# Re-timed stages of the last attention layer, plus reordered start-up loads, low-half work and layer-2 to layer-3 staging

A Trainium2 kernel in raw Bass, reviewed for correctness before it was run.

## The reference

~~~python
import numpy as np
import jax
import jax.numpy as jnp
def _softmax(x, axis=-1):
    return jax.nn.softmax(x, axis=axis)
def _gelu(x):
    return jax.nn.gelu(x, approximate=True)
def _silu(x):
    return jax.nn.silu(x)
def _sigmoid(x):
    return jax.nn.sigmoid(x)
def _layernorm(x, axis=-1, eps=1e-05):
    m = jnp.mean(x, axis=axis, keepdims=True)
    v = jnp.var(x, axis=axis, keepdims=True)
    return (x - m) / jnp.sqrt(v + eps)
def _scatter_add(tgt, idx, src, axis=0):
    return tgt.at[idx].add(src)
def _segment_sum(src, seg, n):
    return jax.ops.segment_sum(src, seg, n)
kernel_name = 'mk_adj_resnorm_d4_adj_r2_d1d8d0'
def setup_inputs(seed: int=0):
    np.random.seed(seed)
    _w = jnp.asarray
    def _rec_inputs():
        import jax
        import jax.numpy as jnp
        _gk = jax.random.key(seed)
        x = -9.806e-05 + 1 * jax.random.normal(jax.random.fold_in(_gk, 1), (16, 512, 64), jnp.float32)
        _a = jax.random.bernoulli(jax.random.fold_in(_gk, 2), 0.015625, (512, 512))
        _a = jnp.logical_or(_a, jnp.eye(512, dtype=bool))
        _af = _a.astype(jnp.float32)
        _af = _af * jax.random.uniform(jax.random.fold_in(_gk, 3), (512, 512), jnp.float32, 0.05, 1)
        adj = _af
        return (x, adj)
    x, adj = _rec_inputs()
    def _L0_gnn_setup():
        import jax, jax.numpy as jnp
        import numpy as np
        MAX_STEPS = 3
        key = jax.random.key(seed)
        ks = jax.random.split(key, 7)
        B, N, D = (1, 4096, 64)
        return {'causal_vars': jax.random.normal(ks[0], (B, N, D), dtype=jnp.float32), 'adj_matrix': jax.random.uniform(ks[1], (N, N), dtype=jnp.float32), 'intervention_value': jax.random.normal(ks[2], (B, D), dtype=jnp.float32), 'W1': jax.random.normal(ks[3], (D, 2 * D), dtype=jnp.float32) * (1.0 / np.sqrt(2 * D)), 'b1': jax.random.normal(ks[4], (D,), dtype=jnp.float32) * 0.01, 'W2': jax.random.normal(ks[5], (D, D), dtype=jnp.float32) * (1.0 / np.sqrt(D)), 'b2': jax.random.normal(ks[6], (D,), dtype=jnp.float32) * 0.01, 'intervention_idx': 0}
    _L0_gnn_all = _L0_gnn_setup()
    _L0_gnn_in = {k: v for k, v in _L0_gnn_all.items() if k in ('intervention_value', 'W1', 'b1', 'W2', 'b2')}
    del _L0_gnn_all
    def _L1_gnn_setup():
        import jax, jax.numpy as jnp
        import numpy as np
        NEG_INF = -1e+16
        def gat_layer(x, graph, W, b):
            h = x @ W
            s = jnp.einsum('bnd,bmd->bnm', h, h) * graph
            s = jnp.where(s == 0.0, NEG_INF, s)
            a = jax.nn.softmax(s, axis=2)
            return jnp.einsum('bnm,bmd->bnd', a, h) + b
        key = jax.random.key(seed)
        k1, k2, k3, k4, k5, k6 = jax.random.split(key, 6)
        B, N, C_IN, HID, HEADS, C_OUT = (16, 512, 64, 128, 8, 64)
        flow_x = jax.random.normal(k1, (B, N, C_IN), dtype=jnp.float32)
        graph = jax.random.randint(k2, (N, N), 0, 2).astype(jnp.float32)
        Wh = jax.random.normal(k3, (HEADS, C_IN, HID), dtype=jnp.float32)
        bh = jax.random.normal(k4, (HEADS, HID), dtype=jnp.float32)
        W_out = jax.random.normal(k5, (HID * HEADS, C_OUT), dtype=jnp.float32)
        b_out = jax.random.normal(k6, (C_OUT,), dtype=jnp.float32)
        return {'flow_x': flow_x, 'graph': graph, 'Wh': Wh, 'bh': bh, 'W_out': W_out, 'b_out': b_out}
    _L1_gnn_all = _L1_gnn_setup()
    _L1_gnn_in = {k: v for k, v in _L1_gnn_all.items() if k in ('Wh', 'bh', 'W_out', 'b_out')}
    del _L1_gnn_all
    def _L2_gnn_setup():
        import jax, jax.numpy as jnp
        import numpy as np
        key = jax.random.key(seed)
        k1, k2, k3 = jax.random.split(key, 3)
        B, N, D = (4, 4096, 64)
        X = jax.random.normal(k1, (B, N, D), dtype=jnp.float32)
        A = jax.random.uniform(k2, (N, N), dtype=jnp.float32)
        W = jax.random.truncated_normal(k3, -2.0, 2.0, (D, D), dtype=jnp.float32) * 0.05
        return {'X': X, 'A': A, 'W': W}
    _L2_gnn_all = _L2_gnn_setup()
    _L2_gnn_in = {k: v for k, v in _L2_gnn_all.items() if k in ('W',)}
    del _L2_gnn_all
    def _L3_gnn_setup():
        import jax, jax.numpy as jnp
        import numpy as np
        ALPHA = 0.2
        key = jax.random.key(seed)
        k1, k2, k3, k4 = jax.random.split(key, 4)
        B, N, Din, Dout = (8, 1024, 64, 64)
        x = jax.random.normal(k1, (B, N, Din), dtype=jnp.float32)
        adj = (jax.random.uniform(k2, (N, N)) < 0.05).astype(jnp.float32)
        lim_w = float(np.sqrt(6.0 / (Din + Dout)))
        weight = jax.random.uniform(k3, (Din, Dout), dtype=jnp.float32, minval=-lim_w, maxval=lim_w)
        lim_a = float(np.sqrt(6.0 / (2 * Dout + 1)))
        a = jax.random.uniform(k4, (2 * Dout, 1), dtype=jnp.float32, minval=-lim_a, maxval=lim_a)
        bias = jnp.zeros((Dout,), dtype=jnp.float32)
        return {'x': x, 'adj': adj, 'weight': weight, 'a': a, 'bias': bias}
    _L3_gnn_all = _L3_gnn_setup()
    _L3_gnn_in = {k: v for k, v in _L3_gnn_all.items() if k in ('weight', 'a', 'bias')}
    del _L3_gnn_all
    return {'x': x, 'adj': adj, 'L0_gnn_intervention_value': _L0_gnn_in['intervention_value'], 'L0_gnn_W1': _L0_gnn_in['W1'], 'L0_gnn_b1': _L0_gnn_in['b1'], 'L0_gnn_W2': _L0_gnn_in['W2'], 'L0_gnn_b2': _L0_gnn_in['b2'], 'L1_gnn_Wh': _L1_gnn_in['Wh'], 'L1_gnn_bh': _L1_gnn_in['bh'], 'L1_gnn_W_out': _L1_gnn_in['W_out'], 'L1_gnn_b_out': _L1_gnn_in['b_out'], 'L2_gnn_W': _L2_gnn_in['W'], 'L3_gnn_weight': _L3_gnn_in['weight'], 'L3_gnn_a': _L3_gnn_in['a'], 'L3_gnn_bias': _L3_gnn_in['bias']}
def reference(x, adj, L0_gnn_intervention_value, L0_gnn_W1, L0_gnn_b1, L0_gnn_W2, L0_gnn_b2, L1_gnn_Wh, L1_gnn_bh, L1_gnn_W_out, L1_gnn_b_out, L2_gnn_W, L3_gnn_weight, L3_gnn_a, L3_gnn_bias):
    import jax
    import jax.numpy as jnp
    def _L0_gnn_ref(causal_vars, adj_matrix, intervention_value, W1, b1, W2, b2, intervention_idx):
        import jax, jax.numpy as jnp
        import numpy as np
        MAX_STEPS = 3
        v = causal_vars.at[:, intervention_idx].set(intervention_value)
        for _ in range(MAX_STEPS):
            effects = jnp.einsum('nm,bmd->bnd', adj_matrix, v)
            h = jnp.concatenate([v, effects], axis=-1)
            h = jax.nn.relu(jnp.einsum('bnk,dk->bnd', h, W1) + b1)
            v = jnp.einsum('bnk,dk->bnd', h, W2) + b2
        return v
    def _L1_gnn_ref(flow_x, graph, Wh, bh, W_out, b_out):
        import jax, jax.numpy as jnp
        import numpy as np
        NEG_INF = -1e+16
        def gat_layer(x, graph, W, b):
            h = x @ W
            s = jnp.einsum('bnd,bmd->bnm', h, h) * graph
            s = jnp.where(s == 0.0, NEG_INF, s)
            a = jax.nn.softmax(s, axis=2)
            return jnp.einsum('bnm,bmd->bnd', a, h) + b
        heads = jax.vmap(lambda W, b: gat_layer(flow_x, graph, W, b))(Wh, bh)
        H, B, N, D = heads.shape
        cat = jnp.moveaxis(heads, 0, 2).reshape(B, N, H * D)
        x = jax.nn.leaky_relu(cat, negative_slope=0.01)
        out = gat_layer(x, graph, W_out, b_out)
        return jax.nn.leaky_relu(out, negative_slope=0.01)
    def _L2_gnn_ref(X, A, W):
        import jax, jax.numpy as jnp
        import numpy as np
        n = A.shape[0]
        A_td = A + jnp.eye(n, dtype=A.dtype)
        deg = jnp.sum(A_td, axis=1)
        dinv = jax.lax.rsqrt(deg)
        A_hat = dinv[:, None] * A_td * dinv[None, :]
        H = jnp.einsum('bmd,nm->bnd', X, A_hat)
        X_p = jnp.einsum('bnd,kd->bnk', H, W)
        return X_p
    def _L3_gnn_ref(x, adj, weight, a, bias):
        import jax, jax.numpy as jnp
        import numpy as np
        ALPHA = 0.2
        N = adj.shape[0]
        adj = adj.at[jnp.diag_indices(N)].set(1.0)
        h = jnp.einsum('bni,io->bno', x, weight)
        D = h.shape[-1]
        e_src = h @ a[:D, 0]
        e_dst = h @ a[D:, 0]
        e = jax.nn.leaky_relu(e_src[:, :, None] + e_dst[:, None, :], negative_slope=ALPHA)
        e = adj[None, :, :] * e
        attention = jax.nn.softmax(e, axis=-1)
        h_prime = jnp.einsum('bij,bjd->bid', attention, h)
        return h_prime + bias
    x = _layernorm(x + _L0_gnn_ref(x, adj, L0_gnn_intervention_value, L0_gnn_W1, L0_gnn_b1, L0_gnn_W2, L0_gnn_b2, 0), axis=-1)
    x = _layernorm(x + _L1_gnn_ref(x, adj, L1_gnn_Wh, L1_gnn_bh, L1_gnn_W_out, L1_gnn_b_out), axis=-1)
    x = _layernorm(x + _L2_gnn_ref(x, adj, L2_gnn_W), axis=-1)
    x = _layernorm(x + _L3_gnn_ref(x, adj, L3_gnn_weight, L3_gnn_a, L3_gnn_bias), axis=-1)
    return x
_drawn_inputs = setup_inputs
def setup_inputs(seed=0):
    import zlib
    import numpy as np
    out = dict(_drawn_inputs(seed))
    spreads = {'L3_gnn_bias': (0.0, 0.1)}
    factors = {'L0_gnn_intervention_value': 5.617,
     'L0_gnn_b1': 5.249,
     'L1_gnn_b_out': 7.919,
     'L3_gnn_a': 8.0}
    for name, (base, spread) in spreads.items():
        noise = np.random.default_rng([zlib.crc32(name.encode()), seed]).standard_normal(out[name].shape)
        drawn = base * np.exp(spread * noise) if base else spread * noise
        out[name] = jnp.asarray(drawn.astype(out[name].dtype))
    for name, factor in factors.items():
        out[name] = (out[name] * factor).astype(out[name].dtype)
    return out
~~~

## The kernel before

This version passed the check below.

Parts that the change does not touch are left out, as marked.

~~~python
from contextlib import ExitStack
import concourse.bass as bass
from concourse import mybir
ALU = mybir.AluOpType
ACT = mybir.ActivationFunctionType
AX = mybir.AxisListType
F32 = mybir.dt.float32
F32R = mybir.dt.float32r
I32 = mybir.dt.int32
P = 128
B = 16
N = 512
D = 64
T = N // P
HEADS = 8
HID = 128
LN_EPS = 1e-5
CHUNKS = 4
SLOTS = 4
LAG = 3
LOWEST = -3.0e38
def value_wait(engine, semaphore, value):
# ... lines 23 to 26 left out
def gnn_stack_program(nc, x, adj, iv, W1, b1, W2, b2, Wh, bh, Wo, bo, W_l2, W_l3, a_l3, bias_l3, out):
    with ExitStack() as ctx:
        def sb(name, shape, dt=F32):
            return ctx.enter_context(nc.sbuf_tensor(name, shape, dt))
        def sem(name):
            return ctx.enter_context(nc.semaphore(name))
        X = sb("X", [P, T, B * D])
        G = sb("G", [P, B * T * D])
        V = G[:, :].rearrange("p (t c) -> p t c", t=T)
        XT = sb("XT", [P, B * N], F32R)
        A = sb("A", [P, T, N])
# ... lines 38 to 63 left out
        GR = T * B
# ... lines 65 to 91 left out
        AT = pT[:, 0, :, :]
# ... lines 93 to 109 left out
        banks = [ctx.enter_context(nc.psum_tensor(f"bank{i}", [P, N], F32)) for i in range(8)]
# ... lines 111 to 164 left out
        CB = B // CHUNKS
        STEPS = 3
# ... lines 167 to 225 left out
        def wm_raw_pair(i):
            return wm_raw[:, :, :].rearrange("p h k -> p (h k)")[:, bass.ds(i // B * (4 * HID), 4 * HID)]
        def batch_of(ph, i, unit_in_pair):
            carry, u = divmod(unit_in_pair, 2)
            return (i + carry) % B if ph.kind == "heads" else 2 * (i + carry) + u
        block = ctx.enter_context(nc.Block())
        @block.sync
        def _(sp):
# ... lines 234 to 248 left out
            for t in range(T):
                sp.dma_start(X[:, t, :].rearrange("p (b d) -> p b d", b=B),
                             x[:, t * P:(t + 1) * P, :].rearrange("b p d -> p b d")).then_inc(s_x, 16)
            pairs = B * HEADS // 2
            def load_biases(i):
                if exists(i, pairs):
                    value_wait(sp, heads.hb, 2 * i)
                    sp.dma_start(bb_pair[:, :, :], bh[bass.ds(i // B * 2, 2), :].rearrange("(a u) o -> a (u o)", a=1)
                                 .to_broadcast([P, 2 * HID])).then_inc(s_bb, 16)
            def load_projection(i, u):
                if exists(i, pairs):
# ... lines 260 to 272 left out
            for c in range(CHUNKS):
                sp.wait_ge(s_normed, 3 * CHUNKS + c + 1)
                for t in range(T):
                    sp.dma_start(out[c * CB:(c + 1) * CB, t * P:(t + 1) * P, :].rearrange("b p d -> p b d"),
                                 x_chunk(c)[:, t, :].rearrange("p (b d) -> p b d", b=CB)).then_inc(s_out, 16)
            sp.wait_ge(s_out, 16 * T * CHUNKS)
        @block.gpsimd
        def _(pool):
# ... lines 281 to 288 left out
            for i in range(B // 2 // SLOTS):
                for s in range(SLOTS):
# ... lines 291 to 295 left out
                    pool.tensor_tensor(v_lo[s][:, :, :], vs, v_hi[s][:, :, :].bitcast(F32),
                                       ALU.subtract).then_inc(s_l0_stage[s], 1)
            pool.wait_ge(s_wts, 16 * N_WTS)
            pool.tensor_copy(W3_hi[:, :, :], W3_sb[:, :, :]).then_inc(s_w3, 1)
            pool.wait_ge(s_w3, 1)
            pool.tensor_tensor(W3_lo[:, :, :], W3_sb[:, :, :], W3_hi[:, :, :].bitcast(F32),
                               ALU.subtract).then_inc(s_w3, 1)
            def attention(ph):
                def body(i, p):
                    for k in range(8):
# ... lines 306 to 308 left out
                        if exists(n, ph.tiles):
                            value_wait(pool, ph.mx, n + 1)
                            value_wait(pool, ph.E if ph.kind == "last" else ph.P, n - 3)
                            after_wait()
                            slot = slice(k % 4, k % 4 + 1)
# ... lines 314 to 323 left out
                        if t == 1 and ph.kind == "heads" and exists(q, ph.units):
                            value_wait(pool, ph.hb_hi, q + 1)
                            after_wait()
                            pool.tensor_tensor(hb_lo[:, 2 * p:2 * p + 2, 2 * u:2 * u + 2, :],
                                               hb_heads[:, 2 * p:2 * p + 2, 2 * u:2 * u + 2, :],
                                               hb_hi[:, 2 * p:2 * p + 2, 2 * u:2 * u + 2, :].bitcast(F32),
                                               ALU.subtract).then_inc(ph.hb_lo, 1)
                        if t == 2 and ph.kind != "last" and exists(q + 1, ph.units):
                            value_wait(pool, ph.hr, q + 2)
                            after_wait()
                            pool.tensor_tensor(hl[0:ph.k, other, :], hf[0:ph.k, other, :],
                                               hr[0:ph.k, other, :].bitcast(F32), ALU.subtract).then_inc(ph.hl, 1)
                        if t == 2 and ph.kind == "outer" and exists(q + 2, ph.units):
                            value_wait(pool, ph.h_pe, q + 2)
# ... lines 338 to 340 left out
                        if t == 3 and u == 0 and ph.kind == "heads" and exists(i + 1, ph.units // 2):
                            value_wait(pool, ph.wm_hi, i + 2)
                            after_wait()
                            pool.tensor_tensor(wm_lo[1 - p][:, :, :].rearrange("p k o -> p (k o)"),
                                               wm_raw_pair(i + 1),
                                               wm_hi[1 - p][:, :, :].rearrange("p k o -> p (k o)").bitcast(F32),
                                               ALU.subtract).then_inc(ph.wm, 1)
                if ph.kind == "outer":
                    pool.wait_ge(heads.G, heads.units)
                iterations(pool, ph.units, body)
            def low_half_x(j):
                def body(i):
                    for s in range(4):
                        value_wait(pool, s_xt_hi[j], 4 * i + s + 1)
                        after_wait()
                        pool.tensor_tensor(x_st[s][:, :, 1, :], X[:, :, bass.ds((4 * i + s) * D, D)],
                                           x_st[s][:, :, 0, :].bitcast(F32), ALU.subtract).then_inc(s_xt_st[j], 1)
                body(0)
                if j == 0:
# ... lines 360 to 364 left out
                    for t in range(T):
                        pool.wait_ge(s_at2_hi, t + 1)
                        pool.tensor_tensor(AT_lo[:, t, :], AT[:, t, :], AT_hi[:, t, :].bitcast(F32),
                                           ALU.subtract).then_inc(s_at2_lo, 1)
                with pool.Fori(1, B // 4) as i:
                    body(i)
# ... lines 371 to 373 left out
            for i in range(B // 2 // SLOTS):
                for s in range(SLOTS):
                    pool.wait_ge(s_l2_hi[s], i + 1)
                    pool.tensor_tensor(v_lo[s][:, :, :], v_st[s][:, :, :], v_hi[s][:, :, :].bitcast(F32),
                                       ALU.subtract).then_inc(s_l2_stage[s], 1)
            pool.wait_ge(s_deg, 1)
            for t in range(T):
                nc.gpsimd.affine_select(out=A[:, t, :], in_=A[:, t, :], compare_op=ALU.not_equal, fill=1.0,
                                        base=t * P, pattern=[[-1, N]], channel_multiplier=1).then_inc(s_a1, 1)
            low_half_x(1)
            attention(last)
        @block.scalar
        def _(act):
            for j, w in enumerate((W1[:, 0:D], W1[:, D:2 * D], W2, W_l2)):
                act.dma_start(w_dup[:, j, :, :], w.unsqueeze(1).to_broadcast([D, 2, D])).then_inc(s_w0, 16)
            for c in range(2):
                act.dma_start(b1_col[c * D:(c + 1) * D, :], b1.rearrange("(p a) -> p a", a=1)).then_inc(s_w0, 16)
                act.dma_start(b2_col[c * D:(c + 1) * D, :], b2.rearrange("(p a) -> p a", a=1)).then_inc(s_w0, 16)
            for c in range(2):
                for u in range(2):
                    act.dma_start(wm_raw[c * D:(c + 1) * D, :, u * HID:(u + 1) * HID],
                                  Wh.rearrange("(h u) i o -> u i h o", u=2)[u]).then_inc(s_wraw, 16)
            for mt in range(T):
                act.wait_ge(s_at_pe, mt + 1)
                nc.scalar.copy(AT[:, mt, :], banks[mt][:, :]).then_inc(s_at, 1)
                nc.scalar.copy(AT_hi[:, mt, :], banks[mt][:, :]).then_inc(s_at_hi, 1)
            for h in range(2):
                act.wait_ge(s_whT_pe, h + 1)
                nc.scalar.copy(whT[:, h, :], banks[5 + h][:, :]).then_inc(s_whT, 1)
            act.wait_ge(s_iv, 16)
            for s in range(SLOTS):
                act.copy(v_hi[s][:, :, :], V[:, :, s * 2 * D:(s + 1) * 2 * D]).then_inc(s_l0_sthi[s], 1)
            def square(j, c):
                act.wait_ge(s_centered, j * CHUNKS + c + 1)
                act.activation(squares(c), x_chunk(c), ACT.Square).then_inc(s_squared, 1)
            def take_root(j, c):
                act.wait_ge(s_var, j * CHUNKS + c + 1)
                act.activation(root[:, c * T * CB:(c + 1) * T * CB], vare[:, c * T * CB:(c + 1) * T * CB],
                               ACT.Sqrt).then_inc(s_root, 1)
            def evacuate_x(j, b):
                act.wait_ge(s_xt_pe[j], b + 1)
                act.copy(XT[:, b * N:(b + 1) * N], banks[b % 4][:, :]).then_inc(s_xt[j], 1)
            def high_half_x(j, c):
                act.wait_ge(s_normed, 2 * j * CHUNKS + c + 1)
                for b in range(c * CB, (c + 1) * CB):
                    if b >= 4:
# ... lines 420 to 456 left out
            for t in range(T):
                act.wait_ge(s_at2, t + 1)
                act.copy(AT_hi[:, t, :], AT[:, t, :]).then_inc(s_at2_hi, 1)
            def attention(ph):
                kd = ph.k
                def body(i, p):
                    for k in range(8):
                        u, t = k // T, k % T
                        q, n = 2 * i + u, 8 * i + k
                        other = (u + 1) % 2
                        if t == 3 and ph.kind == "heads" and exists(q - 2, ph.units):
                            value_wait(act, ph.AV, q - 1)
                            value_wait(act, ph.z, q - 2)
                            act.activation(rel[:, :], banks[6 + u][:, :], ACT.Relu, scale=0.99).then_inc(ph.rel, 1)
                        if ph.kind == "last" and exists(n, ph.tiles):
                            value_wait(act, ph.es, q + 1)
                            value_wait(act, ph.lr, n - 1)
                            act.activation(t1[:, k % 2, :], banks[u][:, :], ACT.Identity,
                                           bias=es[:, u, t, 0:1]).then_inc(ph.t1, 1)
                        if t == 2 and exists(q + 1, ph.units):
                            value_wait(act, ph.h_pe, q + 2)
                            act.copy(hf[0:kd, other, :], banks[4][0:kd, :]).then_inc(ph.hf, 1)
                            if ph.kind != "last":
                                act.copy(hr[0:kd, other, :], banks[4][0:kd, :]).then_inc(ph.hr, 1)
                        if exists(n - LAG, ph.tiles):
                            kp = (k - LAG) % 8
                            value_wait(act, ph.T, n - LAG + 1)
                            value_wait(act, ph.AV, (q if t >= LAG else q - 1) - 1)
                            tiles = banks[2 + kp % 2][:, :].rearrange("p (m c) -> p m c", m=T)
                            if ph.kind == "heads" and kp % T >= 2:
# ... lines 487 to 492 left out
                        if t == 1 and ph.kind == "heads" and exists(q, ph.units):
                            value_wait(act, ph.hb, q + 1)
                            act.copy(hb_hi[:, 2 * p:2 * p + 2, 2 * u:2 * u + 2, :],
                                     hb_heads[:, 2 * p:2 * p + 2, 2 * u:2 * u + 2, :]).then_inc(ph.hb_hi, 1)
                        if t == 0 and u == 1 and ph.kind == "heads" and exists(i + 1, ph.units // 2):
                            value_wait(act, ph.hn_pe, 2 * i + 2)
                            act.copy(xs[:, :], XT[:, bass.ds((i + 1) % B * N, N)]).then_inc(ph.xs, 1)
                        if t == 3 and u == 0 and ph.kind == "heads" and exists(i + 1, ph.units // 2):
                            value_wait(act, ph.hn_pe, 2 * i)
                            act.copy(wm_hi[1 - p][:, :, :].rearrange("p k o -> p (k o)"), wm_raw_pair(i + 1))\
                               .then_inc(ph.wm_hi, 1)
                        if ph.kind == "last":
                            if exists(n - 1, ph.tiles):
                                kp = (k - 1) % 8
                                value_wait(act, ph.neg, n)
                                value_wait(act, ph.T, n - 4)
                                value_wait(act, ph.rec, (q if t >= 1 else q - 1) - 1)
                                act.activation(pr[:, kp % 4, :], sc[:, kp % 4, :], ACT.Exp,
                                               bias=ng[:, kp % 4:kp % 4 + 1],
# ... lines 512 to 538 left out
            high_half_x(0, 2)
            high_half_x(0, 3)
            for b in range(B - 4, B):
                evacuate_x(0, b)
            attention(heads)
            attention(outer)
            layernorm(1)
            for i in range(B // 2 // SLOTS):
                for s in range(SLOTS):
                    evacuate_product(i, s)
                if i + 1 < B // 2 // SLOTS:
                    for s in range(SLOTS):
                        high_half_values(i + 1, s)
                for c in range(2 * i, 2 * i + 2):
                    square(2, c)
                for c in range(2 * i, 2 * i + 2):
                    take_root(2, c)
            for c in range(CHUNKS):
                high_half_x(1, c)
            for b in range(B - 4, B):
                evacuate_x(1, b)
            attention(last)
            layernorm(3)
        @block.tensor
        def _(pe):
            def transpose(to, of, parts=P):
                return pe.transpose(to, of, ident[0:parts, 0:parts])
            pe.wait_ge(s_id, 1)
            pe.wait_ge(s_adj, 16 * T)
            for mt in range(T):
                for t in range(T):
                    mm = transpose(banks[mt][:, t * P:(t + 1) * P], A[:, t, mt * P:(mt + 1) * P])
                mm.then_inc(s_at_pe, 1)
            pe.wait_ge(s_wraw, 16 * 4)
            for h in range(HEADS):
                mm = transpose(banks[5 + h // 4][:, h % 4 * P:(h % 4 + 1) * P],
# ... lines 575 to 589 left out
            pe.wait_ge(s_m, 2)
            pe.wait_ge(s_at_hi, T)
            pe.wait_ge(s_at_lo, T)
            def split_product(bank, s):
                for m in range(T):
# ... lines 595 to 638 left out
            def attention(ph):
# ... lines 640 to 644 left out
                def body(i, p):
                    for k in range(8):
# ... lines 647 to 649 left out
                        if ph.kind != "last" and exists(n, ph.tiles):
# ... lines 651 to 654 left out
                            if ph.kind == "heads":
                                xt = XT[:, bass.ds(batch_of(ph, i, u) * N, N)]
                                pe.matmul(banks[k % 2][:, :], high, xt, start=True, stop=False)
                                pe.matmul(banks[k % 2][:, :], low, xt, start=False, stop=True).then_inc(ph.S, 1)
                            else:
                                pe.matmul(banks[k % 2][:, :], high, hr[0:kd, u, :], start=True, stop=False)
                                pe.matmul(banks[k % 2][:, :], high, hl[0:kd, u, :], start=False, stop=False)
                                pe.matmul(banks[k % 2][:, :], low, hr[0:kd, u, :], start=False, stop=True)\
                                  .then_inc(ph.S, 1)
                        if t == 3 and ph.kind == "last" and exists(q + 1, ph.units):
                            value_wait(pe, ph.hf, q + 2)
                            value_wait(pe, ph.es, q + 1)
                            value_wait(pe, ph.t1, 4 * q)
                            for m in range(T):
                                pe.matmul(banks[5][:, 2 * m:2 * m + 2], hf[0:D, other, m * P:(m + 1) * P],
                                          a_src[:, :], start=True, stop=True)
                            pe.matmul(banks[other][:, :], a_dst_bc[:, :], hf[0:D, other, :],
                                      start=True, stop=True).then_inc(ph.es_pe, 1)
                        if exists(n - LAG, ph.tiles):
                            kp = (k - LAG) % 8
                            value_wait(pe, ph.E if ph.kind == "last" else ph.P, n - LAG + 1)
                            value_wait(pe, ph.PT, n - LAG - 1)
                            if ph.kind == "heads" and kp % T < 2:
                                value_wait(pe, ph.PT_lo, 2 * (q if t == 3 else q - 1) + kp % T - 1)
                            for m in range(T):
                                mm = transpose(banks[2 + kp % 2][:, m * P:(m + 1) * P],
# ... lines 681 to 683 left out
                        if exists(qa, ph.units):
                            if part == 0:
                                value_wait(pe, ph.PT, 4 * qa + 4)
                                value_wait(pe, ph.hb, 2 * (i + u) if ph.kind == "heads" else qa + 1)
                                value_wait(pe, ph.z, qa - 1)
                            if ph.kind == "heads":
# ... lines 690 to 700 left out
                                mm = pe.matmul(right, low, pT_hi[:, slot, part, :], start=False,
                                               stop=(part == T - 1))
                            else:
                                for m in range(T):
                                    mm = pe.matmul(banks[6 + slot][:, part * D:(part + 1) * D],
                                                   pT[:, slot, m, part * P:(part + 1) * P], hb[:, slot, m, 0:D],
                                                   start=(m == 0), stop=(m == T - 1))
                            if part == T - 1:
                                mm.then_inc(ph.AV, 1)
                        if t == 1 and exists(q + 1, ph.units):
                            if ph.kind == "heads":
                                value_wait(pe, ph.hb, q + 1)
                                value_wait(pe, ph.wm, i + 1 + u)
                                w = p if u == 0 else 1 - p
                                hidden(i, u, q, wm_hi[w][:, 2 + other, :], wm_lo[w][:, 2 + other, :])
                            elif ph.kind == "outer":
                                value_wait(pe, ph.hr, q + 1)
                                value_wait(pe, ph.stage, q + 2)
                                pe.nop(nofuse=True)
# ... lines 720 to 722 left out
                            else:
                                value_wait(pe, ph.hb, q)
                                hidden(i, u, q, W3_hi[:, :, :].rearrange("i c o -> i (c o)"),
                                       W3_lo[:, :, :].rearrange("i c o -> i (c o)"))
                        if t == 2 and ph.kind == "heads" and exists(q - 3, ph.units):
                            value_wait(pe, ph.z, q - 2)
                            value_wait(pe, ph.share, q - 3)
                            value_wait(pe, s_wo[other], 16 * (i - 1 + u))
                            for m in range(T):
                                mm = pe.matmul(banks[5][:, m * D:(m + 1) * D], z[:, m * P:(m + 1) * P],
                                               wo_slot[other][:, :], start=True, stop=True)
                            mm.then_inc(ph.G_pe, 1)
                        if t == 3 and ph.kind == "heads" and exists(q + 1, ph.units):
                            w, first = (p, 2) if u == 0 else (1 - p, 0)
                            value_wait(pe, ph.hr, q + 2)
                            value_wait(pe, ph.xs, i + 1 + u)
                            for m in range(2):
                                node = xs[:, (first + m) * P:(first + m + 1) * P]
                                to = banks[4][:, m * 2 * HID:(m + 1) * 2 * HID]
                                pe.matmul(to, node, wm_hi[w][:, 0:2, :].rearrange("p k o -> p (k o)"),
                                          start=True, stop=False)
                                mm = pe.matmul(to, node, wm_lo[w][:, 0:2, :].rearrange("p k o -> p (k o)"),
                                               start=False, stop=True)
                            mm.then_inc(ph.hn_pe, 1)
                        if t == 3 and ph.kind == "last" and exists(q, ph.units):
                            value_wait(pe, ph.hf, q + 2 if exists(q + 1, ph.units) else q + 1)
                            w = kd
                            pe.nop(nofuse=True)
                            for m in range(T):
                                mm = transpose(banks[4][:, m * w:(m + 1) * w], hf[0:kd, u, m * P:(m + 1) * P], kd)
                            mm.then_inc(ph.hn_pe, 1)
                if ph.kind == "outer":
                    pe.wait_ge(heads.G, heads.units)
                if ph.kind == "last":
                    pe.wait_ge(s_adb, 1)
                    pe.wait_ge(s_w3, 2)
# ... lines 759 to 763 left out
            pe.wait_ge(s_at2_lo, T)
            pe.wait_ge(outer.z, outer.units)
            for i in range(B // 2 // SLOTS):
                for s in range(SLOTS):
# ... lines 768 to 777 left out
                pe.wait_ge(s_l2_ev[s], 2 * (B // 2 // SLOTS))
            transposed_x(1)
            attention(last)
        @block.vector
        def _(dve):
            dve.wait_ge(s_adj, 16 * T)
            dve.tensor_reduce(deg[:, :], A[:, :, :], AX.X, ALU.add).then_inc(s_degsum, 1)
            dve.wait_ge(s_degsum, 1)
            dve.tensor_scalar(deg[:, :], deg[:, :], 1.0, None, ALU.add).then_inc(s_deg, 1)
            dve.wait_ge(s_wdup_pe, 1)
            dve.wait_ge(s_bd0, 1)
            for j in range(4):
                for c in range(2):
                    dve.tensor_copy(w_bd[c * D:(c + 1) * D, j, c * D:(c + 1) * D],
                                    banks[4][c * D:(c + 1) * D, j * D:(j + 1) * D]).then_inc(s_bd, 1)
            for h in range(2):
                dve.wait_ge(s_m_pe, h + 1)
                dve.tensor_copy(wm_raw[:, 2 * h:2 * h + 2, 2 * HID:4 * HID],
                                banks[(7, 5)[h]][:, :].rearrange("p (a k) -> p a k", a=2)).then_inc(s_m, 1)
            for mt in range(T):
                dve.wait_ge(s_at_hi, mt + 1)
                dve.tensor_tensor(AT_lo[:, mt, :], AT[:, mt, :], AT_hi[:, mt, :].bitcast(F32),
                                  ALU.subtract).then_inc(s_at_lo, 1)
            steps = [0]
            def chained(ins):
                steps[0] += 1
                ins.then_inc(s_ln_step, 1)
                dve.wait_ge(s_ln_step, steps[0])
            def per_node(a):
                return a.rearrange("p (t b) -> p t b", t=T).unsqueeze(3).to_broadcast([P, T, CB, D])
            def stats(a, c):
                return a[:, c * T * CB:(c + 1) * T * CB]
# ... lines 810 to 815 left out
            def variance(j, c):
                dve.wait_ge(s_squared, j * CHUNKS + c + 1)
                v = stats(vare, c)
                chained(dve.tensor_reduce(v.rearrange("p (t b) -> p t b", t=T),
                                       squares(c).rearrange("p t (b d) -> p t b d", d=D), AX.X, ALU.add))
                dve.tensor_scalar(v, v, 1.0 / D, LN_EPS, ALU.mult, ALU.add).then_inc(s_var, 1)
            def normalise(j, c):
                x4 = x_chunk(c).rearrange("p t (b d) -> p t b d", d=D)
                r, w = stats(rstd, c), stats(newt, c)
                dve.wait_ge(s_root, j * CHUNKS + c + 1)
                chained(dve.reciprocal(r, stats(root, c)))
                chained(dve.tensor_tensor(w, r, r, ALU.mult))
# ... lines 828 to 838 left out
            def layernorm(j):
                for k in range(CHUNKS + 2):
                    if k < CHUNKS:
                        center(j, k)
                    if 1 <= k <= CHUNKS:
                        variance(j, k - 1)
                    if k >= 2:
                        normalise(j, k - 2)
                        if j == 1:
                            dve.wait_ge(s_normed, j * CHUNKS + k - 1)
                            for p in range(CB // 2):
                                pair = (k - 2) * (CB // 2) + p
                                scale_values(pair // SLOTS, pair % SLOTS)
            dve.wait_ge(s_x, 16 * T)
            for i in range(B // 2 // SLOTS):
                for g in range(GROUPS0):
                    step = (g - 1) % 4
                    for s in range(SLOTS):
                        value = g > 0 and step == 3
                        if s % 2 == 0 and not value:
                            continue
                        bank = banks[2 * s + g % 2]
                        if value and g < GROUPS0 - 1:
                            dve.wait_ge(s_l0_hi[s], (STEPS - 1) * i + (g - 1) // 4 + 1)
                        else:
                            dve.wait_ge(s_l0_pe[s], GROUPS0 * i + g + 1)
                        if g == 0:
# ... lines 866 to 870 left out
                        elif step == 2:
                            ins = dve.tensor_scalar(vT_sb[s], bank[:, :], b2_col[:, 0:1], None, ALU.add)
                        elif g < GROUPS0 - 1:
                            ins = dve.tensor_tensor(v_lo[s][:, :, :].rearrange("p t c -> p (t c)"), bank[:, :],
                                                    v_hi[s][:, :, :].rearrange("p t c -> p (t c)").bitcast(F32),
                                                    ALU.subtract)
                        else:
                            c = (SLOTS * i + s) * 2 * D
                            xs = X[:, :, c:c + 2 * D]
                            ins = dve.tensor_tensor(xs, bank[:, :].rearrange("p (t c) -> p t c", t=T), xs, ALU.add)
                        ins.then_inc(s_l0_ev[s], 1)
                    if i == 0 and g == 1:
                        dve.wait_ge(s_wts, 16 * N_WTS)
                        dve.tensor_copy(a_dst_bc[:, :], a_dst[:, 0:1].to_broadcast([D, P])).then_inc(s_adb, 1)
                    if i == 0 and g == 2:
                        dve.wait_ge(s_deg, 2)
                        chained(dve.reciprocal(dinv[:, :], root[:, 0:T]))
                        chained(dve.tensor_tensor(newt[:, 0:T], dinv[:, :], dinv[:, :], ALU.mult))
                        chained(dve.tensor_tensor(newt[:, 0:T], newt[:, 0:T], deg[:, :], ALU.mult))
# ... lines 890 to 900 left out
            def attention(ph):
                done = ph.share if ph.kind == "heads" else ph.z
                def body(i, p):
                    for k in range(8):
# ... lines 905 to 907 left out
                        if exists(n, ph.tiles):
                            if ph.kind == "last":
# ... lines 910 to 915 left out
                                value_wait(dve, ph.E, n - 3)
                                src = lr[:, k % 2, :]
                            else:
                                value_wait(dve, ph.S, n + 1)
                                value_wait(dve, ph.P, n - 3)
                                src = banks[k % 2][:, :]
                            dve.nop(nofuse=True)
                            dve.tensor_tensor_reduce(sc[:, k % 4, :], src, A[:, t, :], 1.0, LOWEST, ALU.mult, ALU.max,
                                                     mx[:, k % 4:k % 4 + 1]).then_inc(ph.mx, 1)
                        if t == 3 and ph.kind == "last" and exists(q + 1, ph.units):
                            value_wait(dve, ph.es_pe, q + 2)
                            dve.tensor_copy(es[:, other, :, :], banks[5][:, 0:2 * T].rearrange("p (t c) -> p t c", t=T))\
                               .then_inc(ph.es, 1)
                        if ph.kind != "last" and exists(n - 1, ph.tiles):
                            kp = (k - 1) % 8
                            value_wait(dve, ph.E, n)
                            value_wait(dve, ph.cc, n)
                            value_wait(dve, ph.T, n - 4)
                            value_wait(dve, ph.rec, (q if t >= 1 else q - 1) - 1)
                            dve.scalar_tensor_tensor(out=pr[:, kp % 4, :], in0=sc[:, kp % 4, :],
                                                     scalar=cc[:, kp % 4:kp % 4 + 1], in1=ex[:, kp % 4, :],
                                                     op0=ALU.not_equal, op1=ALU.mult,
                                                     accum_out=ls[:, kp // T, kp % T:kp % T + 1]).then_inc(ph.P, 1)
                        if t in (1, 2) and ph.kind == "heads" and exists(q - 1, ph.units):
# ... lines 940 to 942 left out
                            dve.tensor_tensor(pT_lo[:, other, :, cols],
                                              banks[2 + kp % 2][:, :].rearrange("p (m c) -> p m c", m=T),
                                              pT_hi[:, other, :, cols].bitcast(F32), ALU.subtract)\
                               .then_inc(ph.PT_lo, 1)
                        if t == 0 and ph.kind == "heads" and exists(q, ph.units):
                            value_wait(dve, ph.hn_pe, q + 1)
                            value_wait(dve, ph.AV, 2 * i - 2)
                            value_wait(dve, s_bb, 16 * (i + 1))
                            dve.tensor_tensor(hb_heads[:, 2 * p:2 * p + 2, 2 * u:2 * u + 2, :],
                                              banks[4][:, :].rearrange("p (t h c) -> p h t c", t=2, h=2),
                                              bb_pair[:, :, :].unsqueeze(2).to_broadcast([P, 2, 2, HID]),
                                              ALU.add).then_inc(ph.hb, 1)
                        if t == 0 and ph.kind != "heads" and exists(q - 1, ph.units):
                            value_wait(dve, ph.AV, q - 2)
                            if ph.kind == "last":
                                value_wait(dve, ph.hn_pe, q)
                            if ph.kind == "outer":
                                dve.tensor_copy(hb[:, other, :, 0:D],
                                                G[:, bass.ds(batch_of(ph, i, u - 1) * T * D, T * D)]
                                                .rearrange("p (t d) -> p t d", t=T)).then_inc(ph.hb, 1)
                            else:
                                dve.tensor_copy(hb[:, other, :, 0:D],
                                                banks[4][:, 0:T * D].rearrange("p (t c) -> p t c", t=T))\
                                   .then_inc(ph.hb, 1)
                        if t == 3 and ph.kind == "heads" and exists(q - 3, ph.units):
                            value_wait(dve, ph.G_pe, q - 2)
                            value_wait(dve, ph.G, q - 3)
                            value_wait(dve, ph.rec, q - 2)
                            dve.tensor_tensor(share[:, :, :], banks[5][:, 0:T * D].rearrange("p (t d) -> p t d", t=T),
                                              rc[:, other, :].unsqueeze(2).to_broadcast([P, T, D]), ALU.mult)\
                               .then_inc(ph.share, 1)
                        if t == 3 and exists(q - 1, ph.units):
                            value_wait(dve, ph.E if ph.kind == "last" else ph.P, 4 * q)
                            value_wait(dve, done, q - 2)
                            dve.reciprocal(rc[:, other, :], ls[:, other, :]).then_inc(ph.rec, 1)
                        if t == 3 and exists(q - 2, ph.units):
                            if ph.kind == "heads":
# ... lines 980 to 984 left out
                            else:
                                value_wait(dve, ph.AV, q - 1)
                                value_wait(dve, ph.rec, q - 1)
                                value_wait(dve, ph.z, q - 2)
# ... lines 989 to 1020 left out
            attention(outer)
            dve.wait_ge(outer.z, outer.units)
            layernorm(1)
            for i in range(B // 2 // SLOTS):
# ... lines 1025 to 1041 left out
            attention(last)
            dve.wait_ge(last.z, last.units)
            layernorm(3)
_INS = ["x", "adj", "L0_gnn_intervention_value", "L0_gnn_W1", "L0_gnn_b1", "L0_gnn_W2", "L0_gnn_b2",
        "L1_gnn_Wh", "L1_gnn_bh", "L1_gnn_W_out", "L1_gnn_b_out", "L2_gnn_W",
        "L3_gnn_weight", "L3_gnn_a", "L3_gnn_bias"]
_OUTS = [((B, N, D), "float32")]
def kernel(**inputs):
# ... lines 1050 to 1055 left out
    for name in _INS:
        a = _np.ascontiguousarray(inputs[name])
        arrays[f"in_{name}_dram"] = a
        args.append(nc.dram_tensor(f"in_{name}_dram", a.shape, _mybir.dt.from_np(a.dtype), kind="ExternalInput").ap())
    for i, (shape, dtype) in enumerate(_OUTS):
        dt = _mybir.dt.from_np(_np.dtype(dtype))
        args.append(nc.dram_tensor(f"out_{i}_dram", shape, dt, kind="ExternalOutput").ap())
# ... lines 1063 to 1066 left out
~~~

## The change

The change shortens stalls without altering the arithmetic. In the last attention phase the hidden projection, its copy, the score vectors, the transposes back to node-major form and the `hb` copy each move one step earlier. ScalarE begins staging the transposed input of the last layer while the second half of layer 2 is still being normalised. At start-up the `Wh` loads go first, the `AT_lo` subtraction no longer waits behind the weight set-up, and VectorE waits for `X` only at the first residual add.

~~~diff
--- before.py
+++ after.py
@@ -383,17 +383,17 @@
             low_half_x(1)
             attention(last)
         @block.scalar
         def _(act):
+            for c in range(2):
+                for u in range(2):
+                    act.dma_start(wm_raw[c * D:(c + 1) * D, :, u * HID:(u + 1) * HID],
+                                  Wh.rearrange("(h u) i o -> u i h o", u=2)[u]).then_inc(s_wraw, 16)
             for j, w in enumerate((W1[:, 0:D], W1[:, D:2 * D], W2, W_l2)):
                 act.dma_start(w_dup[:, j, :, :], w.unsqueeze(1).to_broadcast([D, 2, D])).then_inc(s_w0, 16)
             for c in range(2):
                 act.dma_start(b1_col[c * D:(c + 1) * D, :], b1.rearrange("(p a) -> p a", a=1)).then_inc(s_w0, 16)
                 act.dma_start(b2_col[c * D:(c + 1) * D, :], b2.rearrange("(p a) -> p a", a=1)).then_inc(s_w0, 16)
-            for c in range(2):
-                for u in range(2):
-                    act.dma_start(wm_raw[c * D:(c + 1) * D, :, u * HID:(u + 1) * HID],
-                                  Wh.rearrange("(h u) i o -> u i h o", u=2)[u]).then_inc(s_wraw, 16)
             for mt in range(T):
                 act.wait_ge(s_at_pe, mt + 1)
                 nc.scalar.copy(AT[:, mt, :], banks[mt][:, :]).then_inc(s_at, 1)
                 nc.scalar.copy(AT_hi[:, mt, :], banks[mt][:, :]).then_inc(s_at_hi, 1)
@@ -472,9 +472,9 @@
                             value_wait(act, ph.es, q + 1)
                             value_wait(act, ph.lr, n - 1)
                             act.activation(t1[:, k % 2, :], banks[u][:, :], ACT.Identity,
                                            bias=es[:, u, t, 0:1]).then_inc(ph.t1, 1)
-                        if t == 2 and exists(q + 1, ph.units):
+                        if t == (1 if ph.kind == "last" else 2) and exists(q + 1, ph.units):
                             value_wait(act, ph.h_pe, q + 2)
                             act.copy(hf[0:kd, other, :], banks[4][0:kd, :]).then_inc(ph.hf, 1)
                             if ph.kind != "last":
                                 act.copy(hr[0:kd, other, :], banks[4][0:kd, :]).then_inc(ph.hr, 1)
@@ -548,13 +548,16 @@
                     evacuate_product(i, s)
                 if i + 1 < B // 2 // SLOTS:
                     for s in range(SLOTS):
                         high_half_values(i + 1, s)
+                if i > 0:
+                    for c in range(2 * i - 2, 2 * i):
+                        high_half_x(1, c)
                 for c in range(2 * i, 2 * i + 2):
                     square(2, c)
                 for c in range(2 * i, 2 * i + 2):
                     take_root(2, c)
-            for c in range(CHUNKS):
+            for c in range(CHUNKS - 2, CHUNKS):
                 high_half_x(1, c)
             for b in range(B - 4, B):
                 evacuate_x(1, b)
             attention(last)
@@ -660,9 +663,9 @@
                                 pe.matmul(banks[k % 2][:, :], high, hr[0:kd, u, :], start=True, stop=False)
                                 pe.matmul(banks[k % 2][:, :], high, hl[0:kd, u, :], start=False, stop=False)
                                 pe.matmul(banks[k % 2][:, :], low, hr[0:kd, u, :], start=False, stop=True)\
                                   .then_inc(ph.S, 1)
-                        if t == 3 and ph.kind == "last" and exists(q + 1, ph.units):
+                        if t == 2 and ph.kind == "last" and exists(q + 1, ph.units):
                             value_wait(pe, ph.hf, q + 2)
                             value_wait(pe, ph.es, q + 1)
                             value_wait(pe, ph.t1, 4 * q)
                             for m in range(T):
@@ -706,9 +709,9 @@
                                                    pT[:, slot, m, part * P:(part + 1) * P], hb[:, slot, m, 0:D],
                                                    start=(m == 0), stop=(m == T - 1))
                             if part == T - 1:
                                 mm.then_inc(ph.AV, 1)
-                        if t == 1 and exists(q + 1, ph.units):
+                        if t == (0 if ph.kind == "last" else 1) and exists(q + 1, ph.units):
                             if ph.kind == "heads":
                                 value_wait(pe, ph.hb, q + 1)
                                 value_wait(pe, ph.wm, i + 1 + u)
                                 w = p if u == 0 else 1 - p
@@ -743,9 +746,9 @@
                                           start=True, stop=False)
                                 mm = pe.matmul(to, node, wm_lo[w][:, 0:2, :].rearrange("p k o -> p (k o)"),
                                                start=False, stop=True)
                             mm.then_inc(ph.hn_pe, 1)
-                        if t == 3 and ph.kind == "last" and exists(q, ph.units):
+                        if t == 2 and ph.kind == "last" and exists(q, ph.units):
                             value_wait(pe, ph.hf, q + 2 if exists(q + 1, ph.units) else q + 1)
                             w = kd
                             pe.nop(nofuse=True)
                             for m in range(T):
@@ -783,8 +786,12 @@
             dve.wait_ge(s_adj, 16 * T)
             dve.tensor_reduce(deg[:, :], A[:, :, :], AX.X, ALU.add).then_inc(s_degsum, 1)
             dve.wait_ge(s_degsum, 1)
             dve.tensor_scalar(deg[:, :], deg[:, :], 1.0, None, ALU.add).then_inc(s_deg, 1)
+            for mt in range(T):
+                dve.wait_ge(s_at_hi, mt + 1)
+                dve.tensor_tensor(AT_lo[:, mt, :], AT[:, mt, :], AT_hi[:, mt, :].bitcast(F32),
+                                  ALU.subtract).then_inc(s_at_lo, 1)
             dve.wait_ge(s_wdup_pe, 1)
             dve.wait_ge(s_bd0, 1)
             for j in range(4):
                 for c in range(2):
@@ -793,12 +800,8 @@
             for h in range(2):
                 dve.wait_ge(s_m_pe, h + 1)
                 dve.tensor_copy(wm_raw[:, 2 * h:2 * h + 2, 2 * HID:4 * HID],
                                 banks[(7, 5)[h]][:, :].rearrange("p (a k) -> p a k", a=2)).then_inc(s_m, 1)
-            for mt in range(T):
-                dve.wait_ge(s_at_hi, mt + 1)
-                dve.tensor_tensor(AT_lo[:, mt, :], AT[:, mt, :], AT_hi[:, mt, :].bitcast(F32),
-                                  ALU.subtract).then_inc(s_at_lo, 1)
             steps = [0]
             def chained(ins):
                 steps[0] += 1
                 ins.then_inc(s_ln_step, 1)
@@ -848,9 +851,8 @@
                             dve.wait_ge(s_normed, j * CHUNKS + k - 1)
                             for p in range(CB // 2):
                                 pair = (k - 2) * (CB // 2) + p
                                 scale_values(pair // SLOTS, pair % SLOTS)
-            dve.wait_ge(s_x, 16 * T)
             for i in range(B // 2 // SLOTS):
                 for g in range(GROUPS0):
                     step = (g - 1) % 4
                     for s in range(SLOTS):
@@ -876,8 +878,10 @@
                                                     ALU.subtract)
                         else:
                             c = (SLOTS * i + s) * 2 * D
                             xs = X[:, :, c:c + 2 * D]
+                            if (i, s) == (0, 0):
+                                dve.wait_ge(s_x, 16 * T)
                             ins = dve.tensor_tensor(xs, bank[:, :].rearrange("p (t c) -> p t c", t=T), xs, ALU.add)
                         ins.then_inc(s_l0_ev[s], 1)
                     if i == 0 and g == 1:
                         dve.wait_ge(s_wts, 16 * N_WTS)
@@ -921,9 +925,9 @@
                                 src = banks[k % 2][:, :]
                             dve.nop(nofuse=True)
                             dve.tensor_tensor_reduce(sc[:, k % 4, :], src, A[:, t, :], 1.0, LOWEST, ALU.mult, ALU.max,
                                                      mx[:, k % 4:k % 4 + 1]).then_inc(ph.mx, 1)
-                        if t == 3 and ph.kind == "last" and exists(q + 1, ph.units):
+                        if t == 2 and ph.kind == "last" and exists(q + 1, ph.units):
                             value_wait(dve, ph.es_pe, q + 2)
                             dve.tensor_copy(es[:, other, :, :], banks[5][:, 0:2 * T].rearrange("p (t c) -> p t c", t=T))\
                                .then_inc(ph.es, 1)
                         if ph.kind != "last" and exists(n - 1, ph.tiles):
@@ -951,20 +955,18 @@
                             dve.tensor_tensor(hb_heads[:, 2 * p:2 * p + 2, 2 * u:2 * u + 2, :],
                                               banks[4][:, :].rearrange("p (t h c) -> p h t c", t=2, h=2),
                                               bb_pair[:, :, :].unsqueeze(2).to_broadcast([P, 2, 2, HID]),
                                               ALU.add).then_inc(ph.hb, 1)
-                        if t == 0 and ph.kind != "heads" and exists(q - 1, ph.units):
+                        if t == 0 and ph.kind == "outer" and exists(q - 1, ph.units):
                             value_wait(dve, ph.AV, q - 2)
-                            if ph.kind == "last":
-                                value_wait(dve, ph.hn_pe, q)
-                            if ph.kind == "outer":
-                                dve.tensor_copy(hb[:, other, :, 0:D],
-                                                G[:, bass.ds(batch_of(ph, i, u - 1) * T * D, T * D)]
-                                                .rearrange("p (t d) -> p t d", t=T)).then_inc(ph.hb, 1)
-                            else:
-                                dve.tensor_copy(hb[:, other, :, 0:D],
-                                                banks[4][:, 0:T * D].rearrange("p (t c) -> p t c", t=T))\
-                                   .then_inc(ph.hb, 1)
+                            dve.tensor_copy(hb[:, other, :, 0:D],
+                                            G[:, bass.ds(batch_of(ph, i, u - 1) * T * D, T * D)]
+                                            .rearrange("p (t d) -> p t d", t=T)).then_inc(ph.hb, 1)
+                        if t == 3 and ph.kind == "last" and exists(q, ph.units):
+                            value_wait(dve, ph.AV, q - 1)
+                            value_wait(dve, ph.hn_pe, q + 1)
+                            dve.tensor_copy(hb[:, u, :, 0:D],
+                                            banks[4][:, 0:T * D].rearrange("p (t c) -> p t c", t=T)).then_inc(ph.hb, 1)
                         if t == 3 and ph.kind == "heads" and exists(q - 3, ph.units):
                             value_wait(dve, ph.G_pe, q - 2)
                             value_wait(dve, ph.G, q - 3)
                             value_wait(dve, ph.rec, q - 2)
~~~

## The check

The check is the build for the chip, then a run in the instruction-level simulator with its race detector on. The run must end, and the outputs must be finite and agree with the reference within bounds. The ways it can end:

A. it passes
B. a data race: two accesses to the same memory (SBUF, PSUM or DRAM) that nothing orders, a PSUM bank conflict among them
C. a semaphore race: a wait that different increments can meet, or an increment or clear that is not ordered with a wait and can change what the wait sees
D. deadlock or hang: instructions wait on each other for ever, whether the build finds the cycle, the simulator stops, or the run times out
E. NaN or inf turns up in an output or on the way
F. wrong values: finite, but they differ from the reference by more than the check allows
G. a read of memory that was never written or still holds another tile's data, or an access out of bounds
H. the build refuses the kernel: no space, an operand or instruction that the hardware rules do not allow, or a check of the builder such as low-precision accumulation
I. the chip stops the program with an error

## The review, before the run

**Start-up.** Moving the `wm_raw` loads ahead keeps `s_wraw` and `s_w0` as separate counters with the same totals. `AT_lo` still waits for `s_at_hi`, which depends only on PE transposes and ScalarE copies, so no cycle appears. An alias of `AT_lo` in the elided declarations cannot be excluded. The `s_x` wait now sits before the (0, 0) residual; slot 0 comes first in that group, and the visible VectorE code uses no `X` before it. Safe.

**Layer 2 into layer 3.** `B // 2 // SLOTS` is 2, so chunks 0 and 1 are staged at i = 1 and chunks 2 and 3 afterwards: each once.
- `high_half_x(1, 0)` needs `s_normed` >= 9, whose roots ScalarE took at i = 0.
- `high_half_x(1, 1)` should need the first four PE transposes. PE reaches them after `s_l2_ev[s]` >= 4, which needs the i = 1 products (already evacuated by ScalarE) and VectorE's residual adds. No cycle is visible.
- The `X` columns staged belong to batches 0 to 7, while i = 1 residuals write batches 8 to 15.
- The remaining doubts are the elided VectorE order and possible aliases of `x_st`.

**Last attention, steady state (unit q).**
- Bank 4: `hidden` for q+1 at t = 0 waits `hb >= q`. ScalarE's `hf` copy at t = 1 waits `h_pe >= q+2`. PE's transposes at t = 2 wait `hf >= q+2`. VectorE's `hb` copy at t = 3 waits `hn_pe >= q+1`. This closes while a next unit exists.
- `banks[other]`: PE waits `t1 >= 4q`, so unit q-1's readers are finished.
- Bank 5 and `es`: PE waits `es >= q+1`; VectorE waits `es_pe >= q+2`.
- `hf[other]`: its rewrite follows `h_pe`, which follows the old slot's transposes on PE.
- `hb[:, u]`: `AV >= q-1` covers unit q-2, the slot's previous owner.
- Start: q = -1 issues `hidden` for unit 0 at t = 0, then `hf`, then `es`. The counts match.
- No wait in this chain points at a later step, so no deadlock is visible.

**Last attention, final unit.** This deserves the least trust. At q = 15, `exists(q + 1, ph.units)` is false, so `hidden` is skipped along with its `value_wait(pe, ph.hb, q)`. That wait is what protects bank 4 from one unit's transposes to the next.

PE at t = 2 of q = 15 writes `banks[4][:, m * w:(m + 1) * w]`, columns 0 to 255. VectorE's copy for unit 14 reads `banks[4][:, 0:T * D]`, the same columns, at t = 3 of q = 14 and raises `hb` to 15.

Among the waits PE has passed by then are these:
- The branch's own wait is `hf >= 16`, which says nothing about `hb`.
- The score transposes at n = 62 handle tile 59 and wait `E >= 60`. That traces through `neg` to VectorE's `mx` for tile 59, which VectorE issues before the `hb` copy in the same step.
- The AV wait is `qa + 1` at part 0. The waits on `PT`, `AV` and `z` fit part 0 at t = 3 with qa = q-1, although the defining line is elided. PE's last such wait was then `hb >= 14`, at q = 14; `hb >= 15` comes only at t = 3 of q = 15.

Before the change, the node transposes ran at t = 3, after the AV block in program order. `hb >= 15` was therefore already satisfied at the final unit. Moving them to t = 2 puts them ahead of it.

Timing probably lets the VectorE copy finish first, since exp and the transposes of tile 59 come between, so values would look right. No semaphore orders the two accesses, however. The Trainium skill's PSUM page also says PE and VectorE must be kept apart per bank and quadrant. A race detector should report a VectorE read against a PE write on bank 4.

If part 0 is at t = 2 instead, its `hb >= 15` precedes the transposes and the suspicion closes.

**Numerics.** No operation or dtype changes. The `hb` copy only moves, and its slot parity (`u` for q against `other` for q-1) agrees.

Chances: A 27%, B 60%, C 2%, D 5%, E 1%, F 2%, G 2%, H 1%, I 0%.

Forecast: B.

## The result

The version failed with a data race.

~~~text
PsumBankConflict: PSUM bank conflict (core 0): PE WRITE(bank4) and the earlier DVE READ(bank4) both use PSUM bank 4, partitions 0-31, and nothing orders them: the earlier instruction is DVE instruction #3191 and engine PE is only synchronized with DVE instructions through #3190. Two engines may not access one 2048-byte PSUM bank within the same 32-partition quadrant at the same time, reads included and whether or not their bytes overlap (here partitions 0-127 on DVE and 0-127 on PE): the bank is one single-ported RAM per partition and the hardware does not arbitrate. On trn2 the NEFF runs to completion and NRT reports TRAINIUM_NC_ERROR_TYPE_PSUM_COLLISION (NRT_EXEC_COMPLETED_WITH_ERR, code 1004), a colliding read can return corrupted data and a colliding Activation or DVE write is mostly dropped; measured for every pairing of a PE write, an Activation read or write and a DVE read or write in one block, clean across quadrants and across banks. Order the two with a semaphore wait, or put them on different banks. (neuron-cc's scheduler fences such pairs, in a pass concourse does not run; Tile serializes the accesses to each PSUM bank.)
Prior Instruction I-9886 : DVE TensorCopy wait:S[last_hn_pe]>=15 out=[dt.float32@hb_set:[[512, 128], [1, 256]]] in=[dt.float32@bank4_set:[[512, 128], [1, 256]]]  update:S[last_hb]++1
Current Instruction I-7229 :  PE Matmult out=[dt.float32@bank4_set:[[512, 128], [1, 64]]] in=[dt.float32@ident_set:[[128, 64], [1, 64]], dt.float32@hf_set+512:[[1024, 64], [1, 128]]] start_tensor_calc=True stop_tensor_calc=True is_transpose=True tile_size=(64, 128) tile_position=(0, 0) 
~~~

## The repair

A later version passed the same check. Against the failing version:

~~~diff
--- before.py
+++ after.py
@@ -743,18 +743,19 @@
                                 node = xs[:, (first + m) * P:(first + m + 1) * P]
                                 to = banks[4][:, m * 2 * HID:(m + 1) * 2 * HID]
                                 pe.matmul(to, node, wm_hi[w][:, 0:2, :].rearrange("p k o -> p (k o)"),
                                           start=True, stop=False)
                                 mm = pe.matmul(to, node, wm_lo[w][:, 0:2, :].rearrange("p k o -> p (k o)"),
                                                start=False, stop=True)
                             mm.then_inc(ph.hn_pe, 1)
                         if t == 2 and ph.kind == "last" and exists(q, ph.units):
                             value_wait(pe, ph.hf, q + 2 if exists(q + 1, ph.units) else q + 1)
+                            value_wait(pe, ph.hb, q)
                             w = kd
                             pe.nop(nofuse=True)
                             for m in range(T):
                                 mm = transpose(banks[4][:, m * w:(m + 1) * w], hf[0:kd, u, m * P:(m + 1) * P], kd)
                             mm.then_inc(ph.hn_pe, 1)
                 if ph.kind == "outer":
                     pe.wait_ge(heads.G, heads.units)
                 if ph.kind == "last":
                     pe.wait_ge(s_adb, 1)
~~~

## Why

The fault is on PSUM bank 4 in the last attention phase, at its final unit. Two accesses meet there. VectorE copies the node-major hidden values out with `dve.tensor_copy(hb[:, u, :, 0:D],` from `banks[4][:, 0:T * D]`. PE writes the next unit's transposes into the same columns, `banks[4][:, m * w:(m + 1) * w]`.

The tool's two instructions can be counted out.
- The VectorE copy waits `S[last_hn_pe]>=15`. Its code is `value_wait(dve, ph.hn_pe, q + 1)`, so q = 14. It raises `last_hb` from 14 to 15.
- The PE instruction reads `hf_set+512`, which is slot u = 1 with m = 0, so it belongs to an odd unit. With 16 units, the only unit after 14 is 15.

While a next unit exists, PE takes the needed wait at t = 0. The `hidden` branch there holds `value_wait(pe, ph.hb, q)`, so the copy of unit q - 1 has finished before anything new goes into bank 4. At q = 14 that wait asks for `hb >= 14`.

At q = 15, `exists(q + 1, ph.units)` is false. The projection is skipped and its `hb` wait goes with it. The transposes are guarded by `exists(q, ph.units)` and still run. Their own wait reduces to `hf >= 16`, which ScalarE raises and which says nothing about the copy for unit 14.

The change moved those transposes from t = 3 to t = 2. In the earlier version some wait passed by then covered the copy, since that version passed the check. The AV block's `hb` wait, `qa + 1`, is the likely one. The lines that define `qa` and `part` are left out, so its exact step is not shown. The result shows that no such wait precedes the transposes at t = 2.

The message says PE is synchronized with VectorE through #3190, while the copy is #3191. In code order the instruction directly before the copy at t = 3, the copy's own waits aside, is the `tensor_tensor_reduce` that raises `mx`. This fits a chain from `mx` through `neg` and `E` to PE, which stops one instruction short of the copy.

The repair is the single line `value_wait(pe, ph.hb, q)` before the transposes. At q = 15 it demands `hb >= 15`, which only the completion of the unit 14 copy supplies. The read of bank 4 therefore ends before the write begins. That is a real ordering, so it cures the fault and does not merely quiet the check.

For units up to 14 the line repeats the wait already taken at t = 0. At q = 15 it adds no cycle: the copy stands at t = 3 of q = 14, and it waits on `AV >= 13` and `hn_pe >= 15`, both raised by earlier PE work.

The repair leaves the rest of the change alone, and that version passed. The `wm_raw` loads, the `AT_lo` move, the later `s_x` wait, the earlier `high_half_x(1, c)` calls and the `es` moves therefore have no part in it. Moving the `hb` copy to t = 3 made the read earlier and did not cause the fault.

In this run the checker met the VectorE read before the PE write, and nothing printed shows a wrong value. Whether the two could overlap in time under other engine speeds is not run.

## On a chip

Harm is possible but not shown. The Trainium skill's PSUM page and the tool message both say that a PE write and a VectorE read on one bank and quadrant at the same time give error 1004 and can corrupt the read; a PE write that came first would also replace unit 14's values before they are copied. By the code, the copy directly follows an instruction that PE does wait for through `neg` and `E`, so on most runs it would probably finish first, but nothing guarantees that.

## The review in hindsight

The review was right in both letter and place. The deciding step was to follow the phase past its steady state: "At q = 15, `exists(q + 1, ph.units)` is false, so `hidden` is skipped along with its `value_wait(pe, ph.hb, q)`." It then listed what PE had already waited for and found `hb >= 14` against the needed 15.

Its trace of `E >= 60` back to `mx` for tile 59, issued just before the copy, agrees with the tool's pair #3190 and #3191. It also expected the copy to finish first in time and still be unordered, which matches the message calling the read the earlier access.

It left one condition open: "If part 0 is at t = 2 instead, its `hb >= 15` precedes the transposes and the suspicion closes." The lines that would settle this are left out, so keeping it open was sound. The result closes it against that branch.

## What to carry to other kernels

When a stage of a software pipeline is moved earlier, recheck its waits on the last trip as well as in the steady state. A wait that lives inside a branch guarded by "a next unit exists" vanishes there, and a later stage that relied on it loses its order unless another wait covers it. Check that each writer of a reused PSUM bank is ordered after every earlier reader on another engine, and prefer a wait of the writer's own on that reader's counter, even where it repeats another wait. A chain that reaches the instruction just before the reader on the same engine does not cover the reader.
